# Cross-attention block with RoPE, capped logits and an NF4-quantized gated FFN

A Trainium2 kernel in Tile, and a series of changes to it. Each change is traced through the code, then its result is given.

The kernel projects keys, values and queries as three-pass float32r matmuls over high and low halves, applies rotary embedding, and spills keys and values to DRAM. A loop of 64 iterations then computes scores, capped exponentials, values and the output projection, adding into `acc`. Beside it the generator `quantize` rounds the FFN weights to NF4; `pump` resumes it by credit, and `store` and `end_store` carry its finished blocks and scales to `w12t_d` and `scale_d`. The gated FFN reads these blocks back and writes `acc` plus its result to `out`. Tile derives semaphores and slot waits from the traced accesses, under `tc.manual_schedule()`.

## The inputs

The reference program's inputs, by name, type and shape:

~~~text
x: float32 [8, 128, 512]
ctx_4096: float32 [8, 128, 512]
mask_1x1xSxS2_bk0: bool [1, 1, 128, 128]
L0_xattn_Wq: float32 [512, 4096]
L0_xattn_Wk: float32 [512, 1024]
L0_xattn_Wv: float32 [512, 1024]
L0_xattn_Wo: float32 [4096, 512]
L0_ffn_w1: float32 [1376, 512]
L0_ffn_w2: float32 [1376, 512]
L0_ffn_w3: float32 [512, 1376]
~~~

## The kernel

This version passes the check below.

~~~python
import math
from contextlib import ExitStack
import numpy as np
import concourse.bass as bass
import concourse.tile as tile
from concourse import mybir
from concourse.masks import make_identity
from concourse._compat import with_exitstack
F32 = mybir.dt.float32
F32R = mybir.dt.float32r
BF16 = mybir.dt.bfloat16
I32 = mybir.dt.int32
U8 = mybir.dt.uint8
AF = mybir.ActivationFunctionType
ALU = mybir.AluOpType
AX = mybir.AxisListType
P = 128
B, T, D = 8, 128, 512
NH, NKV, HD = 32, 8, 128
G = NH // NKV
H = 1376
KT = D // P
NHT = (H + P - 1) // P
EPS = 1e-5
ATTN_MULT = 0.08838834764831845
CAP = 30.0
BLK = 64
NG = 44
NF4 = np.array(
    [-1.0, -0.6961928009986877, -0.5250730514526367, -0.39491748809814453,
     -0.28444138169288635, -0.18477343022823334, -0.09105003625154495, 0.0,
     0.07958029955625534, 0.16093020141124725, 0.24611230194568634,
     0.33791524171829224, 0.44070982933044434, 0.5626170039176941,
     0.7229568362236023, 1.0], dtype=np.float32)
BOUNDS = (NF4[:-1] + NF4[1:]) * np.float32(0.5)
BIG = 2.0 ** 100
NEG = [i for i in range(15) if NF4[i] < 0]
POS = [i for i in range(15) if NF4[i + 1] > 0]
def tables():
    e = np.arange(0, HD, 2, dtype=np.float32)
    inv = (np.float32(1.0) / np.float32(10000.0) ** (e / np.float32(HD))).astype(np.float32)
    phase = np.arange(T, dtype=np.float32)[:, None] * inv[None, :]
    phase = np.tile(phase, (1, 2)).T
    cos, sin = np.cos(phase).astype(np.float32), np.sin(phase).astype(np.float32)
    sgn = sin.copy()
    sgn[:HD // 2] *= -1
    bias = np.array([np.nextafter(BOUNDS[i], np.float32(np.inf)) if i in NEG else -BOUNDS[i]
                     for i in range(15)] + [0], dtype=np.float32) * np.float32(BIG)
    return (np.ascontiguousarray(np.stack([cos, sgn], axis=1)),
            np.ascontiguousarray(np.broadcast_to(bias, (P, 16))))
@with_exitstack
def block_kernel(ctx: ExitStack, tc: tile.TileContext, x, ctxt, mask, wq, wk, wv, wo, w1, w2, w3, w12t, w3_t,
                 rope_tab, nf_bias, out):
    nc = tc.nc
    V, S, Q, E = nc.vector, nc.scalar, nc.gpsimd, nc.tensor
    cp = ctx.enter_context(tc.tile_pool(name="const", bufs=1))
    dram = ctx.enter_context(tc.tile_pool(name="dram", bufs=1, space=bass.MemoryType.DRAM))
    ps = ctx.enter_context(tc.tile_pool(name="ps", bufs=2, space=bass.MemoryType.PSUM))
    tp = ctx.enter_context(tc.tile_pool(name="tp", bufs=2))
    nf = ctx.enter_context(tc.tile_pool(name="nf", bufs=2))
    xp = ctx.enter_context(tc.tile_pool(name="xp", bufs=2))
    ctx.enter_context(tc.manual_schedule())
    def bank(tag, name):
        shape = [P, 1024 if tag == "pv" else 512]
        return ps.tile(shape, F32, tag=tag, name=name, bufs=2 if tag == "q" else 1)[:, :512]
    w12t_d = dram.tile([NHT, 2, P, 2, KT, P], F32, name="w12t_d")
    kr_d = dram.tile([NKV, 2, P, 512], F32, name="kr_d")
    v_d = dram.tile([NKV, P, B, HD], F32, name="v_d")
    scale_d = dram.tile([2, 2, 8, NHT * P], F32, name="scale_d")
    scale3_d = dram.tile([2, NG + 2, 4, P], F32, name="scale3_d")
    ident = cp.tile([P, P], F32, name="ident")
    make_identity(nc, ident)
    warm = bank("pv", "warm")
    for k in range(15):
        E.transpose(warm[:, k % 4 * P:(k % 4 + 1) * P], ident, ident)
    tab = cp.tile([P, 2, T], F32, name="tab")
    bias = cp.tile([P, 16], F32, name="bias")
    acc = [cp.tile([P, D], F32, name=f"acc{b}") for b in range(B)]
    def rsqrt(v, y, n, name, E=V):
        i = tp.tile([P, n], I32, tag="rs_i", name=f"i_{name}")
        t = tp.tile([P, n], F32, tag="rs_t", name=f"t_{name}")
        V.tensor_single_scalar(i, v.bitcast(I32), 1, op=ALU.logical_shift_right)
        V.tensor_scalar(y.bitcast(I32), i, -1.0, float(0x5F3759DF), ALU.mult, ALU.add)
        for _ in range(3):
            E.tensor_tensor(t, y, y, ALU.mult)
            if E is V:
                E.scalar_tensor_tensor(t, t, -0.5, v, ALU.mult, ALU.mult)
                E.scalar_tensor_tensor(y, t, 1.5, y, ALU.add, ALU.mult)
            else:
                E.tensor_tensor(t, t, v, ALU.mult)
                E.tensor_scalar(t, t, -0.5, 1.5, ALU.mult, ALU.add)
                E.tensor_tensor(y, y, t, ALU.mult)
    def rsqrt_apart(v, y, n, name):
        p = ps.tile([P, 1024], F32, tag="c", name=f"rp_{name}", bufs=1)
        i, r = p[:, :n].bitcast(I32), p[:, 512:512 + n]
        t = tp.tile([P, n], F32, tag="rs_t", name=f"t_{name}")
        V.tensor_single_scalar(i, v.bitcast(I32), 1, op=ALU.logical_shift_right)
        V.tensor_scalar(r.bitcast(I32), i, -1.0, float(0x5F3759DF), ALU.mult, ALU.add)
        for k in range(3):
            V.tensor_tensor(t, v, r, ALU.mult)
            V.scalar_tensor_tensor(t, t, -0.5, r, ALU.mult, ALU.mult)
            V.scalar_tensor_tensor(y if k == 2 else r, t, 1.5, r, ALU.add, ALU.mult)
    class LayerNorm:
        def __init__(self, bs, name):
            self.bs, self.name = list(bs), name
            self.mv = tp.tile([P, len(self.bs), 2], F32, tag="ln_mv", name=f"mv_{name}")
        def sums(self, b):
            st = tp.tile([P, 6], F32, tag="ln_st", name=f"st_{self.name}_{b}")
            V.bn_stats(st, acc[b])
            V.bn_aggr(self.mv[:, self.bs.index(b)], st)
        def finish(self, engine=V, apart=False):
            n = len(self.bs)
            self.y = tp.tile([P, n], F32, tag="ln_y", name=f"y_{self.name}")
            v = tp.tile([P, n], F32, tag="ln_v", name=f"v_{self.name}")
            if apart:
                S.activation(v, self.mv[:, :, 1], AF.Copy, bias=EPS)
                rsqrt_apart(v, self.y, n, self.name)
                return
            V.tensor_single_scalar(v, self.mv[:, :, 1], EPS, op=ALU.add)
            rsqrt(v, self.y, n, self.name, engine)
        def rows(self, b, tag="xn"):
            i = self.bs.index(b)
            xn = tp.tile([P, D], F32, tag=tag, name=f"xn_{self.name}_{b}")
            V.tensor_scalar(xn, acc[b], self.mv[:, i, 0:1], self.y[:, i:i + 1], ALU.subtract, ALU.mult)
            return xn
    def split(hi, lo, src, engine):
        S.copy(hi, src)
        engine.tensor_tensor(lo, src, hi, ALU.subtract)
    def transposed(hi, lo, src, name, tag):
        pt = bank(tag, f"pt_{name}")
        for k in range(KT):
            E.transpose(pt[:, k * P:(k + 1) * P], src[:, k * P:(k + 1) * P], ident)
        return lambda: split(hi, lo, pt.rearrange("p (k t) -> p k t", k=KT), V)
    def product(out, pairs, start=True, stop=True):
        n = len(pairs)
        for i, ((ah, al), (bh, bl)) in enumerate(pairs):
            for j, (a, b) in enumerate([(ah, bl), (ah, bh), (al, bh)]):
                E.matmul(out, a, b, start=start and i + j == 0, stop=stop and i == n - 1 and j == 2)
    def scales(a, r, w):
        V.tensor_reduce(a, blocks(w), AX.X, ALU.max, apply_absolute_value=True)
        Q.tensor_single_scalar(r, a, 2.0 ** -126, op=ALU.max)
        return lambda: V.reciprocal(r, r)
    def blocks(ap):
        return ap.rearrange("p (b k) -> p b k", k=BLK)
    class Unit:
        p = P
        def tile(self, tag, name, dtype=F32, bufs=2):
            return nf.tile([P, 1024], dtype, tag=tag, name=f"{name}_{self.name}", bufs=bufs)[:self.p, :self.n]
        def bound(self, i):
            m = self.tile("nf_m", f"nm_{i}", BF16, 3)
            up = i in POS
            S.activation(m, self.w, AF.Relu, bias=bias[:self.p, i:i + 1], scale=BIG if up else -BIG)
            step = float(NF4[i + 1] - NF4[i])
            if i == NEG[-1]:
                self.c = ps.tile([P, 1024], F32, tag="c", name=f"nc_{self.name}", bufs=1)[:self.p, :self.n]
                V.tensor_single_scalar(self.c, m, step, op=ALU.min)
            else:
                V.scalar_tensor_tensor(self.c, m, step, self.c, ALU.min,
                                       ALU.subtract if i == POS[0] else ALU.add)
        def normalize(self):
            Q.tensor_tensor(self.w, self.w, self.s, ALU.mult)
        def begin(self):
            self.s = self.scale(0)
    class Down(Unit):
        def __init__(self, h0, h1):
            self.name, self.tiles = f"w3_{h0}", range(h0 // P, (h1 + P - 1) // P)
            self.p, self.n = min(P, h1 - h0), len(self.tiles) * D
        def part(self, t, h):
            i = h - self.tiles[0]
            return t[:, i * D:(i + 1) * D]
        def scale(self, t):
            s = self.tile("nf_s", f"s{t}")
            for h in self.tiles:
                g = 1 + h * P // 32
                src = scale3_d[t, g:g + self.p // 32].rearrange("g e p -> g (e p)")
                for j in range(self.p // 32):
                    nc.sync.dma_start(self.part(s, h)[j * 32:(j + 1) * 32], src[j:j + 1].to_broadcast([32, D]))
            return s
        def load(self):
            self.w = self.tile("nf_w", "w")
            for h in self.tiles:
                nc.sync.dma_start(self.part(self.w, h), w3_t[h * P:h * P + self.p])
            self.s = self.scale(1)
        def finish(self):
            V.tensor_tensor(self.w, self.c, self.s, ALU.mult)
            for h in self.tiles:
                fresh.append(lambda tag, h=h: self.store(h))
        def store(self, h):
            pool, tag, bufs = (f1, "w3t", 8) if h < 8 else (nf, "nf_t", 2) if h < 10 else (xp, "wide", 2)
            t = w3t[h] = pool.tile([P, 2, KT, P], F32R, tag=tag, name=f"w3t_{h}", bufs=bufs)
            own = t.rearrange("p i k c -> p i (k c)")[:self.p].rearrange("p i (c e) -> p i e c", e=4)
            split(own[:, 0], own[:, 1], self.part(self.w, h).rearrange("p (e c) -> p e c", e=4), Q)
    class Up(Unit):
        def __init__(self, js, start, r):
            self.name, self.js, self.start, self.r = f"w12_{js[0]}_{start}", js, start, r
            self.n = len(js) * KT * r
        def parts(self, t):
            n = KT * self.r
            return [(j, t[:, i * n:(i + 1) * n].rearrange("p (k h) -> p k h", k=KT)) for i, j in enumerate(self.js)]
        def scale(self, t):
            s = self.tile("nf_s", f"s{t}")
            for j, part in self.parts(s):
                for half in range(2):
                    src = scale_d[t, j, half::2, self.start:self.start + self.r]
                    nc.sync.dma_start(part[half * BLK:(half + 1) * BLK],
                                      src.unsqueeze(0).to_broadcast([BLK, KT, self.r]))
            return s
        def load(self):
            self.w = self.tile("nf_w", "w")
            n = min(H - self.start, self.r)
            if n < self.r:
                Q.memset(self.w, 0.0)
            for j, part in self.parts(self.w):
                nc.sync.dma_start(part[:, :, :n],
                                  w12t[j].rearrange("k p h -> p k h")[:, :, self.start:self.start + n])
            self.s = self.scale(1)
        def finish(self):
            V.tensor_tensor(self.w, self.c, self.s, ALU.mult)
            for j, part in self.parts(self.w):
                for i in range(self.r // P):
                    fresh.append(lambda tag, h=self.start // P + i, j=j, src=part[:, :, i * P:(i + 1) * P]:
                                 self.store(h, j, src))
        def store(self, h, j, src):
            t = nf.tile([P, 2, KT, P], F32R, tag="nf_t", name=f"dqt_{h}_{j}")
            split(t[:, 0], t[:, 1], src, Q)
            nc.sync.dma_start(w12t_d[h, j], t.bitcast(F32))
    class Scales:
        def __init__(self, h):
            self.h = h
        def load(self):
            self.w = nf.tile([P, 2 * D], F32, tag="nf_t", name=f"ws_{self.h}")
            rows = slice(self.h * P, min(H, self.h * P + P))
            n = rows.stop - rows.start
            if n < P:
                Q.memset(self.w, 0.0)
            for j, w in enumerate((w1, w2)):
                nc.sync.dma_start(self.w[:n, j * D:(j + 1) * D], w[rows])
        def find(self):
            self.s = nf.tile([P, 2, 16], F32, tag="nf_ar", name=f"ar_{self.h}")
            last = scales(self.s[:, 0], self.s[:, 1], self.w)
            def later():
                last()
                fresh.append(self.turn)
            return later
        def turn(self, tag):
            pt = bank(tag, f"pt_ar_{self.h}")[:2 * 16, :P]
            E.transpose(pt, self.s.rearrange("p t b -> p (t b)"), ident)
            def later():
                t = nf.tile([2 * 16, P], F32, tag="nf_st", name=f"art_{self.h}", bufs=1)
                S.copy(t, pt)
                nc.sync.dma_start(scale_d.rearrange("t j b h -> (t j b) h")[:, self.h * P:(self.h + 1) * P], t)
            stored.append(later)
    class Scales3:
        nb = 4 * H // BLK
        s = cp.tile([P, 2, nb], F32, name="ar3")
        def __init__(self, u):
            self.u, self.cols = u, slice(u * 1024, min(4 * H, u * 1024 + 1024))
        def load(self):
            self.w = nf.tile([P, 2 * D], F32, tag="nf_t", name=f"ws3_{self.u}")[:, :self.cols.stop - self.cols.start]
            nc.sync.dma_start(self.w, w3.rearrange("(p e) h -> p (e h)", e=4)[:, self.cols])
        def find(self):
            own = slice(self.cols.start // BLK, self.cols.stop // BLK)
            last = scales(self.s[:, 0, own], self.s[:, 1, own], self.w)
            def later():
                last()
                if self.cols.stop == 4 * H:
                    fresh.append(self.turn)
            return later
        def turn(self, tag):
            pt = bank(tag, "pt_ar3").rearrange("b (t p) -> b t p", p=P)[:self.nb, :2]
            for t in range(2):
                E.transpose(pt[:, t], self.s[:, t], ident)
            def later():
                art = nf.tile([self.nb, 2, P], F32, tag="nf_t", name="art3")
                S.copy(art, pt)
                half = self.nb // 4 + 1
                for e in range(4):
                    first = (0, 21, 43, 64)[e]
                    g = 1 - e % 2
                    for t in range(2):
                        nc.sync.dma_start(
                            scale3_d[t, g:g + 2 * half, e].rearrange("(b g) p -> b g p", g=2),
                            art[first:first + half, t].unsqueeze(1).to_broadcast([half, 2, P]))
            stored.append(later)
    fresh, to_store, stored = [], [], []
    ups = [Up((j,), h * P, 2 * P) for h in range(0, NHT - 1, 2) for j in range(2)] + [Up((0, 1), (NHT - 1) * P, P)]
    units = ups + [Down(h, min(H, h + 2 * P)) for h in range(0, H, 2 * P)]
    both = [Scales(h) for h in range(NHT)]
    found = {0: [(6, both[2]), (12, both[3])]}
    found.update({i: [(12, both[3 + i])] for i in range(1, 8)})
    for i in range(6):
        found.setdefault(3 + i, []).append((14, Scales3(i)))
    def quantize():
        invert = None
        for i, u in enumerate(units):
            for k, b in enumerate(NEG[::-1] + POS):
                u.bound(b)
                if invert:
                    invert()
                    invert = None
                for when, s in found.get(i, ()):
                    if k == when - 4:
                        s.load()
                    if k == when:
                        yield 1
                        invert = s.find()
                if k == 2:
                    u.begin()
                if i + 1 < len(units):
                    if k == (6 if isinstance(units[i + 1], Down) else 10):
                        units[i + 1].load()
                    if k == 13:
                        units[i + 1].normalize()
                yield u.n / 1024
                if k == 14:
                    u.finish()
                    yield u.n / 1024
    credit = [0]
    stream = quantize()
    def pump(n):
        credit[0] += n
        while credit[0] > 0:
            credit[0] -= next(stream, n + credit[0])
    def store(tag="s"):
        if to_store:
            to_store.pop(0)(tag)
        to_store.extend(fresh)
        fresh.clear()
    def end_store():
        if stored:
            stored.pop()()
    def wide(name, pool=xp):
        return pool.tile([P, 2, KT, 512], F32R, tag="wide", name=name)
    wp = ctx.enter_context(tc.tile_pool(name="wp", bufs=2))
    a1 = ctx.enter_context(tc.tile_pool(name="a1", bufs=1))
    with ExitStack() as c1:
        xT = [wide(f"xT_{i}") for i in range(2)]
        cq = a1.tile([P, 2, T], F32, name="cq")
        mt = a1.tile([P, T], F32, name="mt")
        qr = []
        raw_pool = []
        early, again = list(acc), acc[:4]
        def stage(src, shape, name):
            if early or again:
                raw = (early or again).pop(0)
            else:
                raw = raw_pool[-1].tile([P, 512], F32, tag="raw", name=f"raw_{name}", bufs=3 if len(raw_pool) > 1 else 4)
            if len(shape) == 3:
                raw = raw[:, :shape[1] * shape[2]].rearrange("p (k n) -> p k n", k=shape[1])
            nc.sync.dma_start(raw, src)
            return raw
        def columns(w, h, name):
            raw = stage(w[h], [P, KT, HD], name)
            t = wp.tile([P, 2, KT, HD], F32R, tag="wq", name=name, bufs=6)
            return t, lambda: split(t[:, 0], t[:, 1], raw, V if name == "wk_3" else Q)
        def halves(name):
            return tp.tile([P, 2, 4, T], F32, tag="cs", name=f"cs_{name}")
        def rope(dst, src, table, name, engine):
            hd = HD // 2
            every = lambda ap: ap.unsqueeze(1).to_broadcast([P, 4, T])
            src4 = src.rearrange("p (b t) -> p b t", t=T)
            cs = halves(name)
            c, s = cs[:, 0], cs[:, 1]
            S.copy(s[:hd], src4[hd:])
            S.copy(s[hd:], src4[:hd])
            V.tensor_tensor(c, src4, every(table[:, 0]), ALU.mult)
            Q.tensor_tensor(s, s, every(table[:, 1]), ALU.mult)
            return lambda: engine.tensor_tensor(dst, c, s, ALU.add)
        def rope_swapped(src, table, name):
            hd = HD // 2
            cs = halves(name)
            V.tensor_tensor(cs, src.rearrange("p (b t) -> p b t", t=T).unsqueeze(1).to_broadcast([P, 2, 4, T]),
                            table.unsqueeze(2).to_broadcast([P, 2, 4, T]), ALU.mult)
            full = tp.tile([P, 4, T], F32, tag="xn", name=f"full_{name}")
            nc.sync.dma_start(full[:hd], cs[hd:, 1])
            nc.sync.dma_start(full[hd:], cs[:hd, 1])
            def add():
                Q.tensor_tensor(full, cs[:, 0], full, ALU.subtract)
                return full
            return add
        wqt, todo = {}, {}
        def load_q(kv, g):
            wqt[kv, g], todo["q", kv, g] = columns(wq, kv * G + g, f"wq_{kv}_{g}")
        def of_head(u, g):
            if not qr:
                qr.extend(a1.tile([P, 4, 4, T], F32R, tag="qr", name=f"qr_{j}", bufs=2) for j in range(2))
            return [t[:, g] if u % 2 else t[:, :, g] for t in qr]
        def of_batch(u, bb):
            return [t[:, :, bb] if u % 2 else t[:, bb] for t in qr]
        def q_proj(u, g):
            kv, half = divmod(u, 2)
            pq = bank("q", f"pq_{u}_{g}")
            w, t = wqt[kv, g], xT[half]
            product(pq, [((w[:, 0, k], w[:, 1, k]), (t[:, 0, k], t[:, 1, k])) for k in range(KT)])
            if u:
                return lambda: rope_swapped(pq, cq, f"q{u}_{g}")
            def later():
                full = tp.tile([P, 4, T], F32, tag="xn", name=f"full_{g}")
                add = rope(full, pq, cq, f"q0_{g}", V)
                def last():
                    add()
                    split(*of_head(0, g), full, V)
                return last
            return later
        with ExitStack() as c3:
            kv1 = c3.enter_context(tc.tile_pool(name="kv1", bufs=2))
            raw_pool.append(kv1)
            kv1.tile([P, 32], F32, name="apart_1", bufs=1)
            cT = [kv1.tile([P, KT, B * T], F32R, name=f"cT_{i}", bufs=1) for i in range(2)]
            wkt, wvt = {}, {}
            vs = a1.tile([P, 4, 4, HD], F32, tag="qr", name="vs", bufs=2)
            def load_c(half, k):
                cols = slice(half * 512, half * 512 + 512)
                raw = stage(ctxt[k * P:(k + 1) * P, cols], [P, 512], f"c_{half}_{k}")
                return lambda: split(cT[0][:, k, cols], cT[1][:, k, cols], raw, V)
            def load_v(j, k):
                raw = stage(wv[k * P:(k + 1) * P, j * 512:(j + 1) * 512], [P, 512], f"wv_{j}_{k}")
                if (j, k // 2) not in wvt:
                    wvt[j, k // 2] = kv1.tile([P, 2, 2, 512], F32R, tag="wv", name=f"wv_{j}_{k}", bufs=3)
                t = wvt[j, k // 2]
                return lambda: split(t[:, 0, k % 2], t[:, 1, k % 2], raw, (V, Q)[j])
            def load_k3(k, _):
                raw = stage(wk[:3, :, k].rearrange("v p c -> p v c"), [P, 3, HD], f"wk3_{k}")
                for kv in range(3):
                    if k == 0:
                        wkt[kv] = wp.tile([P, 2, KT, HD], F32R, tag="wq", name=f"wk_{kv}", bufs=6)
                def later():
                    for kv in range(3):
                        S.copy(wkt[kv][:, 0, k], raw[:, kv])
                    for kv in range(3):
                        V.tensor_tensor(wkt[kv][:, 1, k], raw[:, kv], wkt[kv][:, 0, k], ALU.subtract)
                return later
            def load_k(kv, _):
                wkt[kv], later = columns(wk, kv, f"wk_{kv}")
                return later
            def load_first_q(g, _):
                load_q(0, g)
                return todo["q", 0, g]
            three = []
            def k_three(half):
                cols = slice(half * 512, half * 512 + 512)
                if half == 0:
                    pks = [bank(tag, f"pk_{kv}_0") for kv, tag in enumerate(("q", "q", "wo"))]
                else:
                    pc = ps.tile([P, 1024], F32, tag="c", name="pk_01_1", bufs=1)
                    pks = [pc[:, :512], pc[:, 512:], bank("s", "pk_2_1")]
                for k in range(KT):
                    steps = [(kv, i) for i in range(3) for kv in range(3)]
                    if half or k == KT - 1:
                        steps.sort()
                    for kv, i in steps:
                        a, b = ((0, 0), (0, 1), (1, 0))[i]
                        E.matmul(pks[kv], wkt[kv][:, a, k], cT[b][:, k, cols], start=k + i == 0,
                                 stop=(k, i) == (KT - 1, 2))
                three.extend(pks)
            def k_proj(kv, half):
                if kv < 3:
                    if kv == 0:
                        k_three(half)
                    pk = three.pop(0)
                else:
                    cols = slice(half * 512, half * 512 + 512)
                    pk = bank("wo" if (kv, half) == (6, 1) else "q", f"pk_{kv}_{half}")
                    w = wkt[kv]
                    product(pk, [((w[:, 0, k], w[:, 1, k]), (cT[0][:, k, cols], cT[1][:, k, cols])) for k in range(KT)])
                def later():
                    kr = kv1.tile([P, 512], F32, tag="kr", name=f"kr_{kv}_{half}")
                    add = rope(kr.rearrange("p (b t) -> p b t", t=T), pk, tab, f"k{kv}_{half}",
                               V if kv < 3 else Q)
                    def last():
                        add()
                        nc.sync.dma_start(kr_d[kv, half], kr)
                    return last
                return later
            def v_proj(j, b):
                own = slice(b * T, b * T + T)
                pv = bank(("pv", "wo")[b % 2], f"pvp_{j}_{b}")
                product(pv, [((cT[0][:, k, own], cT[1][:, k, own]),
                              (wvt[j, k // 2][:, 0, k % 2], wvt[j, k // 2][:, 1, k % 2])) for k in range(KT)])
                def later():
                    v = vs[:, b % 4]
                    S.copy(v, pv.rearrange("p (a d) -> p a d", a=4))
                    return lambda: nc.sync.dma_start(
                        v_d[4 * j:4 * j + 4, :, b, :].rearrange("a p d -> p a d"), v)
                return later
            mk8 = a1.tile([P, T], U8, name="mk8")
            def masks():
                mf = tp.tile([P, P], F32, tag="xn", name="mf")
                V.tensor_copy(mf, mk8)
                ones = tp.tile([P, P], F32, tag="xn", name="ones")
                Q.memset(ones, 1.0)
                some = tp.tile([P, T], F32, tag="t_some", name="some", bufs=1)
                def turn():
                    pm = bank("s", "pm")
                    E.transpose(pm[:, :T], mf, ident)
                    V.tensor_copy(mt, pm[:, :T])
                def count():
                    pa = bank("s", "pa")
                    E.matmul(pa[:, :T], ones, mt, start=True, stop=True)
                    V.tensor_single_scalar(some, pa[:, :T], 1.0, op=ALU.min)
                    V.tensor_tensor(cq, tab, some.unsqueeze(1).to_broadcast([P, 2, T]), ALU.mult)
                    V.tensor_scalar(some, some, -1.0, 1.0, ALU.mult, ALU.add)
                    V.tensor_tensor(mt, mt, some, ALU.max)
                steps.extend([turn, count])
            def normal(b):
                own = slice(b % 4 * T, b % 4 * T + T)
                return transposed(xT[b // 4][:, 0, :, own], xT[b // 4][:, 1, :, own], xn.pop(b), f"x{b}", "s")
            tiles = [("k", 0, 0), ("k", 1, 0), ("k", 2, 0), ("k", 0, 1), ("k", 1, 1), ("k", 2, 1),
                     ("v", 0, 0), ("v", 0, 1), ("k", 3, 0), ("v", 0, 2), ("k", 3, 1), ("v", 0, 3),
                     ("k", 4, 0), ("v", 0, 4), ("k", 4, 1), ("v", 0, 5), ("k", 5, 0), ("v", 0, 6),
                     ("k", 5, 1), ("v", 0, 7), ("k", 6, 0), ("k", 6, 1), ("k", 7, 0), ("v", 1, 0),
                     ("v", 1, 1), ("k", 7, 1)] + [("v", 1, b) for b in range(2, B)] + [("q", 0, g) for g in range(G)]
            make = {"k": k_proj, "v": v_proj, "q": q_proj}
            plan = [[] for _ in range(len(tiles) + 1)]
            def load_tab(*_):
                nc.sync.dma_start(tab, rope_tab)
                return lambda: None
            load = {"t": load_tab, "w": load_k3, "k": load_k, "c": load_c, "v": load_v, "q": load_first_q}
            loads = [(-1, what, *own) for k in range(KT) for what, own in (("c", (0, k)), ("w", (k, 0)))]
            loads += [(-1, "t", 0, 0)] + [(n, "c", 1, k) for k, n in enumerate((0, 0, 1, 2))]
            loads += [(2 + k // 2, "v", 0, k) for k in range(KT)] + [(5, "k", 3, 0), (9, "k", 4, 0)]
            loads += [(12, "k", 5, 0), (15, "k", 6, 0), (17, "v", 1, 0), (18, "v", 1, 1), (19, "k", 7, 0)]
            loads += [(20, "v", 1, 2), (21, "v", 1, 3)] + [(24 + 2 * g, "q", g, 0) for g in range(G)]
            ready = []
            def advance(n):
                while True:
                    while loads and (early or len(ready) < 4) and loads[0][0] < n + 7:
                        when, what, i, j = loads.pop(0)
                        ready.append((when, load[what](i, j)))
                    if not ready or ready[0][0] > n:
                        return
                    ready.pop(0)[1]()
            plan[2] += [lambda: nc.sync.dma_start(bias, nf_bias), both[0].load]
            plan[1] += [lambda: nc.sync.dma_start(mk8, mask)]
            plan[4] += [both[1].load]
            inverts = []
            plan[6] += [lambda: inverts.append(both[0].find())]
            plan[7] += [lambda: inverts.pop()()]
            plan[8] += [lambda: inverts.append(both[1].find())]
            plan[9] += [lambda: inverts.pop()()]
            plan[12] += [units[0].load]
            plan[14] += [units[0].normalize]
            for b in range(B):
                plan[2 + b].append(lambda b=b: nc.sync.dma_start(acc[b], x[b]))
            ln = LayerNorm(range(B), "x")
            xn, turned = {}, {}
            advance(-1)
            for b in range(B):
                plan[10 + (b + 1) // 2].append(lambda b=b: ln.sums(b))
                plan[18 + 2 * b].append(lambda b=b: xn.update({b: ln.rows(b)}))
                plan[19 + 2 * b].append(lambda b=b: turned.update({b: normal(b)}))
                plan[20 + 2 * b].append(lambda b=b: turned[b]())
            steps = []
            plan[6].append(masks)
            plan[9].append(lambda: steps.pop(0)())
            plan[13].append(lambda: steps.pop(0)())
            plan[15].append(lambda: ln.finish(apart=True))
            evac, last = None, None
            for n, (what, i, j) in enumerate(tiles):
                if n == 4:
                    last()
                    last = None
                done = evac() if evac else None
                evac = make[what](i, j)
                if last:
                    last()
                last = done
                advance(n)
                end_store()
                for f in plan[n]:
                    f()
                if 9 <= n < 19:
                    store()
                if n >= 33:
                    store("wo")
                if n >= 15 and n != 17:
                    pump(2 if n in (24, 28) else 1)
            last()
            evac()()
            for f in plan[len(tiles)]:
                f()
        at = c1.enter_context(tc.tile_pool(name="at", bufs=2))
        raw_pool.append(at)
        wot, krt, vt, em, aT, ad = {}, {}, {}, {}, {}, {}
        def load_o(kv, g):
            h = kv * G + g
            raw = stage(wo[h * HD:(h + 1) * HD], [P, D], f"wo_{kv}_{g}")
            t = wot[kv, g] = at.tile([P, 2, D], F32R, tag="wo", name=f"wo_{kv}_{g}", bufs=8)
            todo["o", kv, g] = lambda: split(t[:, 0], t[:, 1], raw, Q if kv or g > 1 else V)
        def load_key(kv, half):
            raw = stage(kr_d[kv, half], [P, 512], f"kr_{kv}_{half}")
            t = krt[kv, half] = at.tile([P, 2, 512], F32R, tag="kr", name=f"krt_{kv}_{half}", bufs=2)
            todo["k", kv, half] = lambda: split(t[:, 0], t[:, 1], raw, Q if kv else V)
        def load_kv(kv):
            vt[kv] = at.tile([P, B, HD + 1], F32, tag="v", name=f"vt_{kv}")
            nc.sync.dma_start(vt[kv][:, :, :HD], v_d[kv])
            Q.memset(vt[kv][:, :, HD:], 1.0)
        def where(i):
            u, bb = divmod(i, 4)
            return u, u // 2, (u % 2) * 4 + bb, bb
        def scores(i):
            u, kv, b, bb = where(i)
            pl = bank("s", f"pl_{i}")
            k = krt[kv, u % 2][:, :, bb * T:(bb + 1) * T]
            product(pl.rearrange("p (g t) -> p g t", t=T), [((k[:, 0], k[:, 1]), of_batch(u, bb))])
            th = at.tile([P, 512], F32, tag="th", name=f"th_{i}", bufs=3)
            S.activation(th, pl, AF.Tanh, scale=ATTN_MULT / CAP)
            S.activation(th, th, AF.Exp, scale=CAP)
            em[i] = th.rearrange("p (g t) -> p g t", g=G)
            Q.tensor_tensor(em[i], em[i], mt.unsqueeze(1).to_broadcast([P, G, T]), ALU.mult)
        def values(i):
            u, kv, b, bb = where(i)
            ad[i] = at.tile([P, G, HD], F32, tag="ad", name=f"ad_{i}")
            pv = ps.tile([P, G, 256], F32, tag="pv", name=f"pv_{i}", bufs=1)
            for g in range(G):
                E.matmul(pv[:, g, :HD + 1], em[i][:, g], vt[kv][:, b], start=True, stop=True)
            rs = tp.tile([P, G], F32, tag="rs", name=f"rs_{i}")
            V.reciprocal(rs.unsqueeze(2), pv[:, :, HD:HD + 1])
            V.tensor_tensor(ad[i], pv[:, :, :HD], rs.unsqueeze(2).to_broadcast([P, G, HD]), ALU.mult)
        def turn(i):
            aT[i] = at.tile([P, 2, G, T], F32R, tag="aT", name=f"aT_{i}")
            transposed(aT[i][:, 0], aT[i][:, 1], ad[i].rearrange("p g d -> p (g d)"), f"a{i}", "q")()
        def project(i):
            u, kv, b, bb = where(i)
            po = bank("wo", f"po_{i}")
            product(po, [((aT[i][:, 0, g], aT[i][:, 1, g]), (wot[kv, g][:, 0], wot[kv, g][:, 1]))
                         for g in range(G)])
            V.tensor_tensor(acc[b], acc[b], po, ALU.add)
        load_kv(0)
        early.extend(at.tile([P, 512], F32, tag="th", name=f"raw_{name}", bufs=3) for name in ("kr_0", "wo_0"))
        load_key(0, 0)
        todo["k", 0, 0]()
        for g in range(G):
            load_o(0, g)
        end_store()
        N = 2 * NKV * 4
        xT2 = {}
        def normal2(b, xn, tag):
            if b % 4 == 0:
                xT2[b // 4] = wide(f"xT2_{b // 4}")
            t = xT2[b // 4]
            own = slice(b % 4 * T, b % 4 * T + T)
            return transposed(t[:, 0, :, own], t[:, 1, :, own], xn, f"y{b}", tag)
        w12, hT, ups = {}, {}, []
        def load_w12(h):
            w12[h] = [wp.tile([P, 2, KT, P], F32R, tag="wq", name=f"w12_{h}_{j}", bufs=6) for j in range(2)]
            for j in range(2):
                if h < 3:
                    nc.sync.dma_start(w12[h][j].bitcast(F32), w12t_d[h, j])
                else:
                    nc.gpsimd.dma_start(w12[h][j], w12t_d[h, j])
        def gate_up(half, h, pool=None, between=None):
            t = xT2[half]
            pg, pu = bank("q", f"pg_{half}_{h}"), bank(("pv", "wo")[len(ups) % 2], f"pu_{half}_{h}")
            ups.append(h)
            def one(w, p):
                product(p, [((w[:, 0, k], w[:, 1, k]), (t[:, 0, k], t[:, 1, k])) for k in range(KT)])
            one(w12[h][0], pg)
            if between:
                between()
            one(w12[h][1], pu)
            if h % 4 == 0:
                shape, name = [P, min(4, NHT - h), 512], f"hT_{half}_{h}"
                if h == 0:
                    hT[half, 0] = a1.tile(shape, F32, tag="qr", name=name, bufs=2)
                else:
                    hT[half, h // 4] = pool.tile(shape, F32, tag="hT", name=name, bufs=4)
            def later():
                sg = (at if half + h == 0 else tp).tile([P, 512], F32, tag="th" if half + h == 0 else "cs",
                                                        name=f"sg_{half}_{h}", bufs=3 if half + h == 0 else 2)
                S.activation(sg, pg, AF.Silu)
                V.tensor_tensor(hT[half, h // 4][:, h % 4], sg, pu, ALU.mult)
            return later
        adds, whole = [], []
        due = {1: [("o", 0, g) for g in range(G)]}
        xn = {}
        def turned(ks, tags):
            for f in [normal2(k, xn[k], tag) for k, tag in zip(ks, tags)]:
                f()
        for i in range(N):
            u, kv, b, bb = where(i)
            s8 = i % 8
            tiles = {0: (0, 1), 1: (2,), 2: (3,), 3: ()}.get(i, (bb,)) if u + 1 < 2 * NKV else ()
            adds += [f() for f in [q_proj(u + 1, g) for g in tiles]]
            if kv + 1 < NKV:
                if s8 == 2:
                    load_kv(kv + 1)
                if s8 < 4:
                    load_q(kv + 1, s8)
                else:
                    load_o(kv + 1, s8 - 4)
                due.setdefault(i + (2 if i < 4 else 1), []).append(("q" if s8 < 4 else "o", kv + 1, s8 % 4))
            if s8 == (0 if kv else 2):
                load_key(kv, 1)
                due.setdefault(i + 1, []).append(("k", kv, 1))
            if s8 == 4 and kv + 1 < NKV:
                load_key(kv + 1, 0)
                due.setdefault(i + 1, []).append(("k", kv + 1, 0))
            if i == 1:
                todo[due[1].pop(0)]()
            if whole:
                *own, full = whole.pop(0)
                split(*of_head(*own), full, Q)
            if i > 3:
                store()
                end_store()
            pump(1.5 if 3 < i < 58 else 1 if i == 58 else 0.5 if i == 3 else 0)
            if 0 <= i - 3:
                project(i - 3)
            if i in (59, 61):
                ln = LayerNorm((i - 59, i - 58), f"y{i - 59}")
            if 0 <= i - 2:
                turn(i - 2)
            if 59 <= i < 63:
                ln.sums(i - 59)
            if 0 <= i - 1:
                values(i - 1)
            if i == 1:
                todo[due[1].pop(0)]()
            if adds:
                whole.append((u + 1, bb, adds.pop(0)()))
            scores(i)
            if i == 61:
                xn.update({k: pair.rows(k, "xn") for k in (0, 1)})
            pump(1.65 if 3 < i < 58 else 2 if i == 58 else 2.65 if i == 3 else 0)
            if i == 62:
                turned((0, 1), "qq")
            if i in (60, 62):
                ln.finish(Q)
                pair = ln
            for k in due.pop(i, ()):
                todo[k]()
            if i >= 61:
                load_w12(i - 61)
        xn.update({k: pair.rows(k, "cs") for k in (2, 3)})
        project(N - 3)
        turned((2,), "s")
        turn(N - 2)
        values(N - 1)
        turned((3,), "q")
        ln = LayerNorm((4, 5), "y1")
        ln.sums(4)
        ln.sums(5)
        project(N - 2)
        turn(N - 1)
        ln.finish()
        xn.update({k: ln.rows(k) for k in (4, 5)})
        ln = LayerNorm((6, 7), "y2")
        ln.sums(6)
        evac = gate_up(0, 0, between=lambda: project(N - 1))
        ln.sums(7)
        turned((4, 5), ("s", "wo"))
        ln.finish()
        xn.update({k: ln.rows(k, "cs") for k in (6, 7)})
        evac()
        evac = gate_up(0, 1)
        turned((6, 7), ("s", "pv"))
    f1 = ctx.enter_context(tc.tile_pool(name="f1", bufs=2))
    f1.tile([P, 32], F32, name="apart_2", bufs=1)
    w3t, hs = {}, {}
    last_hs, last_at = [(6, 0), (6, 1), (7, 0), (7, 1)], []
    def split_h(b, i):
        n = min(4, NHT - 4 * i)
        if (b, i) in last_hs:
            w = last_hs.index((b, i))
            if not last_at:
                last_at.append(wide("hs_67"))
            t = hs[b, i] = last_at[0][:, :, :, w * P:(w + 1) * P]
        else:
            t = hs[b, i] = wp.tile([P, 2, KT, P], F32R, tag="wq", name=f"hs_{b}_{i}", bufs=6)
        split(t[:, 0, :n], t[:, 1, :n], hT[b // 4, i][:, :, b % 4 * T:b % 4 * T + T], V)
    order = [(0, 2), (1, 0), (1, 1), (1, 2)] + [(half, h) for h in range(3, NHT) for half in range(2)]
    most = [(b, i) for b in range(6) for i in range(2)]
    down = most + [(b, 2) for b in (4, 0, 1, 2, 3, 5)] + [(b, i) for b in range(6, B) for i in range(3)]
    to_split = [k for k in down if k not in last_hs]
    last = len(order) - 1
    w12_at = {1: 3, 2: 4, 5: 5, 7: 6, 9: 7, 11: 8, 13: 9, 15: 10}
    for n, (half, h) in enumerate(order):
        evac()
        evac = gate_up(half, h, f1)
        pump((3.6 if n < last - 3 else 2.6) if n > 0 else 0)
        store()
        if n in w12_at:
            load_w12(w12_at[n])
        if n >= last - 3:
            split_h(*to_split.pop(0))
    evac()
    pv = ps.tile([P, 1024], F32, tag="pv", name="pd_45", bufs=1)
    pd = [bank("q", "pd_0"), bank("q", "pd_1"), bank("s", "pd_2"), bank("wo", "pd_3"), pv[:, :512], pv[:, 512:]]
    pairs = {}
    for b, i in down:
        if to_split:
            split_h(*to_split.pop(0))
        if i == 2 and b < 4:
            split_h(*last_hs[b])
        mine = pairs.setdefault(b, [])
        for h in range(4 * i, min(NHT, 4 * i + 4)):
            m = min(P, H - h * P)
            t, s = w3t[h].rearrange("p i k c -> p i (k c)"), hs[b, i]
            mine.append(((s[:m, 0, h % 4], s[:m, 1, h % 4]), (t[:m, 0], t[:m, 1])))
        if (b, i) in most:
            if i == 1:
                product(pd[b], mine, stop=False)
                mine.clear()
            pump(2)
            store()
        elif i == 2:
            o = f1.tile([P, D], F32, tag="o", name=f"o_{b}", bufs=4)
            parts = 2 if b == B - 1 else 1
            for j in range(parts):
                own = slice(j * D // parts, (j + 1) * D // parts)
                to = pd[b] if b < 6 else bank(("q", "q", "s")[b - 6 + j], f"pd_{b}_{j}")
                product(to[:, own], [(s, (th[:, own], tl[:, own])) for s, (th, tl) in mine], start=b >= 6)
                V.tensor_tensor(o[:, own], acc[b][:, own], to[:, own], ALU.add)
                nc.sync.dma_start(out[b][:, own], o[:, own])
_INS = ["x", "ctx_4096", "mask_1x1xSxS2_bk0", "L0_xattn_Wq", "L0_xattn_Wk", "L0_xattn_Wv",
        "L0_xattn_Wo", "L0_ffn_w1", "L0_ffn_w2", "L0_ffn_w3"]
def laid_out(name, a):
    if a.dtype == np.bool_:
        return a.reshape(a.shape[-2:])
    if name == "ctx_4096":
        return np.ascontiguousarray(a.reshape(B * T, D).T)
    if name in ("L0_xattn_Wq", "L0_xattn_Wk"):
        return np.ascontiguousarray(a.reshape(KT, P, -1, HD).transpose(2, 1, 0, 3))
    return a
def kernel(**inputs):
    import concourse.bacc as bacc
    from concourse.bass_utils import run_bass_kernel_spmd
    nc = bacc.Bacc("TRN2", target_bir_lowering=False, num_devices=1)
    arrays, args = {}, []
    for name in _INS:
        arrays[f"in_{name}"] = laid_out(name, np.ascontiguousarray(inputs[name]))
    arrays["in_w12t"] = np.stack([np.asarray(inputs[f"L0_ffn_w{j}"]).T.reshape(KT, P, H) for j in (1, 2)])
    arrays["in_w3t"] = np.asarray(inputs["L0_ffn_w3"]).reshape(P, 4, H).transpose(2, 1, 0).reshape(H, D)
    arrays["in_rope"], arrays["in_bias"] = tables()
    for name, a in arrays.items():
        args.append(nc.dram_tensor(name, a.shape, mybir.dt.from_np(a.dtype), kind="ExternalInput").ap())
    args.append(nc.dram_tensor("out", (B, T, D), F32, kind="ExternalOutput").ap())
    with tile.TileContext(nc) as tc:
        block_kernel(tc, *args)
    r = run_bass_kernel_spmd(nc, [arrays], core_ids=[0])
    return r.results[0]["out"]
~~~

## The check

Each version is built for the chip and then run in the instruction-level simulator with its race detector on. The run must end, and the outputs must be finite and agree with the reference within bounds. A version can fail by a data race (a PSUM bank conflict among them), a semaphore race, a deadlock, NaN or inf, wrong values, a read of memory that it has not written, or a refusal by the build. The simulator fills memory that was never written with NaN and refuses most reads of bytes that still belong to an earlier tile. Tile gives a tile its slot at its first write; tiles of one tag take their slots in the order in which the code first writes them, while other ready work may be reordered; a deadlock over slots is found when the kernel is built.

## Change 1, to the kernel above

~~~diff
--- before.py
+++ after.py
@@ -186,6 +186,7 @@
             for h in self.tiles:
                 fresh.append(lambda tag, h=h: self.store(h))
         def store(self, h):
+            leave()
             pool, tag, bufs = (f1, "w3t", 8) if h < 8 else (nf, "nf_t", 2) if h < 10 else (xp, "wide", 2)
             t = w3t[h] = pool.tile([P, 2, KT, P], F32R, tag=tag, name=f"w3t_{h}", bufs=bufs)
             own = t.rearrange("p i k c -> p i (k c)")[:self.p].rearrange("p i (c e) -> p i e c", e=4)
@@ -208,9 +209,9 @@
         def load(self):
             self.w = self.tile("nf_w", "w")
             n = min(H - self.start, self.r)
-            if n < self.r:
-                Q.memset(self.w, 0.0)
             for j, part in self.parts(self.w):
+                if n < self.r:
+                    Q.memset(part[:, :, n:], 0.0)
                 nc.sync.dma_start(part[:, :, :n],
                                   w12t[j].rearrange("k p h -> p k h")[:, :, self.start:self.start + n])
             self.s = self.scale(1)
@@ -221,18 +222,20 @@
                     fresh.append(lambda tag, h=self.start // P + i, j=j, src=part[:, :, i * P:(i + 1) * P]:
                                  self.store(h, j, src))
         def store(self, h, j, src):
+            leave()
             t = nf.tile([P, 2, KT, P], F32R, tag="nf_t", name=f"dqt_{h}_{j}")
             split(t[:, 0], t[:, 1], src, Q)
-            nc.sync.dma_start(w12t_d[h, j], t.bitcast(F32))
+            leaving.append(lambda: nc.sync.dma_start(w12t_d[h, j], t.bitcast(F32)))
     class Scales:
         def __init__(self, h):
             self.h = h
         def load(self):
+            leave()
             self.w = nf.tile([P, 2 * D], F32, tag="nf_t", name=f"ws_{self.h}")
             rows = slice(self.h * P, min(H, self.h * P + P))
             n = rows.stop - rows.start
             if n < P:
-                Q.memset(self.w, 0.0)
+                Q.memset(self.w[n:], 0.0)
             for j, w in enumerate((w1, w2)):
                 nc.sync.dma_start(self.w[:n, j * D:(j + 1) * D], w[rows])
         def find(self):
@@ -256,6 +259,7 @@
         def __init__(self, u):
             self.u, self.cols = u, slice(u * 1024, min(4 * H, u * 1024 + 1024))
         def load(self):
+            leave()
             self.w = nf.tile([P, 2 * D], F32, tag="nf_t", name=f"ws3_{self.u}")[:, :self.cols.stop - self.cols.start]
             nc.sync.dma_start(self.w, w3.rearrange("(p e) h -> p (e h)", e=4)[:, self.cols])
         def find(self):
@@ -271,6 +275,7 @@
             for t in range(2):
                 E.transpose(pt[:, t], self.s[:, t], ident)
             def later():
+                leave()
                 art = nf.tile([self.nb, 2, P], F32, tag="nf_t", name="art3")
                 S.copy(art, pt)
                 half = self.nb // 4 + 1
@@ -282,7 +287,7 @@
                             scale3_d[t, g:g + 2 * half, e].rearrange("(b g) p -> b g p", g=2),
                             art[first:first + half, t].unsqueeze(1).to_broadcast([half, 2, P]))
             stored.append(later)
-    fresh, to_store, stored = [], [], []
+    fresh, to_store, stored, leaving = [], [], [], []
     ups = [Up((j,), h * P, 2 * P) for h in range(0, NHT - 1, 2) for j in range(2)] + [Up((0, 1), (NHT - 1) * P, P)]
     units = ups + [Down(h, min(H, h + 2 * P)) for h in range(0, H, 2 * P)]
     both = [Scales(h) for h in range(NHT)]
@@ -299,7 +304,7 @@
                     invert()
                     invert = None
                 for when, s in found.get(i, ()):
-                    if k == when - 4:
+                    if k == when - 3:
                         s.load()
                     if k == when:
                         yield 1
@@ -307,7 +312,7 @@
                 if k == 2:
                     u.begin()
                 if i + 1 < len(units):
-                    if k == (6 if isinstance(units[i + 1], Down) else 10):
+                    if k == (9 if i in (len(ups) - 1, len(ups)) else 6 if isinstance(units[i + 1], Down) else 10):
                         units[i + 1].load()
                     if k == 13:
                         units[i + 1].normalize()
@@ -329,6 +334,9 @@
     def end_store():
         if stored:
             stored.pop()()
+    def leave():
+        while leaving:
+            leaving.pop(0)()
     def wide(name, pool=xp):
         return pool.tile([P, 2, KT, 512], F32R, tag="wide", name=name)
     wp = ctx.enter_context(tc.tile_pool(name="wp", bufs=2))
@@ -378,7 +386,22 @@
                 Q.tensor_tensor(full, cs[:, 0], full, ALU.subtract)
                 return full
             return add
-        wqt, todo = {}, {}
+        def rope_in_place(dst, src, table, name):
+            hd = HD // 2
+            every = lambda ap: ap.unsqueeze(1).to_broadcast([P, 4, T])
+            src4 = src.rearrange("p (b t) -> p b t", t=T)
+            s = halves(name)[:, 1]
+            S.copy(s[:hd], src4[hd:])
+            S.copy(s[hd:], src4[:hd])
+            V.tensor_tensor(src4, src4, every(table[:, 0]), ALU.mult)
+            Q.tensor_tensor(s, s, every(table[:, 1]), ALU.mult)
+            def last():
+                hi, lo = dst
+                V.tensor_tensor(hi, src4, s, ALU.add)
+                V.tensor_tensor(src4, src4, s, ALU.add)
+                V.tensor_tensor(lo, src4, hi, ALU.subtract)
+            return last
+        wqt, todo, ending = {}, {}, []
         def load_q(kv, g):
             wqt[kv, g], todo["q", kv, g] = columns(wq, kv * G + g, f"wq_{kv}_{g}")
         def of_head(u, g):
@@ -728,6 +751,7 @@
             if i in (60, 62):
                 ln.finish(Q)
                 pair = ln
+            leave()
             for k in due.pop(i, ()):
                 todo[k]()
             if i >= 61:
~~~

The change collects the w12t_d writes of Up.store in `leaving` and issues them through leave(), narrows two memsets to the unloaded part, shifts some load steps, and adds rope_in_place, still uncalled. Two things are to be checked: whether every part of self.w that is read has been written, and whether each held write is issued before its nf_t slot is reused and before load_w12 reads that block.

`H` is 1376, so only the last Up, at `start` 1280 with `r` 128, has `n` = 96 below `r`. Its two parts get columns 0–95 by DMA and 96–127 from `Q.memset(part[:, :, n:], 0.0)`, and they tile all 1024 columns of `self.w`. The other ten load their full 256. For `Scales(10)` two DMAs fill partitions 0–95 and `self.w[n:]` covers the other 32. Nothing unwritten is read.

Tag `nf_t` has two slots and five writers: both `store` methods, both scale loads and `art3`. Each calls `leave()` before its tile, so `leaving` holds at most one write and issues it before the next `nf_t` tile.

Eleven Ups take 11·16 + 15 = 191 resumes of the stream. The projections pay 22, each iteration from `i` = 3 to 57 pays 3.15, and the first pump of `i` = 56 brings 190.45, which runs the last `finish`. Its two stores pop at 58 and 59, the loop's `leave()` issues them, and `load_w12(0)` follows at 61.

Verdict: it passes the check.

Result: the version passed the check.

## Change 2, on top of change 1

~~~diff
--- before.py
+++ after.py
@@ -219,7 +219,7 @@
             V.tensor_tensor(self.w, self.c, self.s, ALU.mult)
             for j, part in self.parts(self.w):
                 for i in range(self.r // P):
-                    fresh.append(lambda tag, h=self.start // P + i, j=j, src=part[:, :, i * P:(i + 1) * P]:
+                    to_store.append(lambda tag, h=self.start // P + i, j=j, src=part[:, :, i * P:(i + 1) * P]:
                                  self.store(h, j, src))
         def store(self, h, j, src):
             leave()
@@ -390,7 +390,7 @@
             hd = HD // 2
             every = lambda ap: ap.unsqueeze(1).to_broadcast([P, 4, T])
             src4 = src.rearrange("p (b t) -> p b t", t=T)
-            s = halves(name)[:, 1]
+            s = tp.tile([P, 4, T], F32, tag="xn", name=f"rs_{name}")
             S.copy(s[:hd], src4[hd:])
             S.copy(s[hd:], src4[:hd])
             V.tensor_tensor(src4, src4, every(table[:, 0]), ALU.mult)
@@ -412,19 +412,13 @@
             return [t[:, :, bb] if u % 2 else t[:, bb] for t in qr]
         def q_proj(u, g):
             kv, half = divmod(u, 2)
-            pq = bank("q", f"pq_{u}_{g}")
+            at_once = (u, g) == (0, G - 1)
+            pq = bank("pv" if at_once else "q", f"pq_{u}_{g}")
             w, t = wqt[kv, g], xT[half]
             product(pq, [((w[:, 0, k], w[:, 1, k]), (t[:, 0, k], t[:, 1, k])) for k in range(KT)])
-            if u:
-                return lambda: rope_swapped(pq, cq, f"q{u}_{g}")
-            def later():
-                full = tp.tile([P, 4, T], F32, tag="xn", name=f"full_{g}")
-                add = rope(full, pq, cq, f"q0_{g}", V)
-                def last():
-                    add()
-                    split(*of_head(0, g), full, V)
-                return last
-            return later
+            if at_once:
+                return lambda: rope_in_place(of_head(u, g), pq, cq, f"q{u}_{g}")
+            return lambda: rope_swapped(pq, cq, f"q{u}_{g}")
         with ExitStack() as c3:
             kv1 = c3.enter_context(tc.tile_pool(name="kv1", bufs=2))
             raw_pool.append(kv1)
@@ -533,7 +527,18 @@
                      ("k", 4, 0), ("v", 0, 4), ("k", 4, 1), ("v", 0, 5), ("k", 5, 0), ("v", 0, 6),
                      ("k", 5, 1), ("v", 0, 7), ("k", 6, 0), ("k", 6, 1), ("k", 7, 0), ("v", 1, 0),
                      ("v", 1, 1), ("k", 7, 1)] + [("v", 1, b) for b in range(2, B)] + [("q", 0, g) for g in range(G)]
-            make = {"k": k_proj, "v": v_proj, "q": q_proj}
+            def first_q(u, g):
+                evac = q_proj(u, g)
+                if g == G - 1:
+                    return evac
+                def later():
+                    add = evac()
+                    def last():
+                        full = add()
+                        tails.append(lambda: split(*of_head(u, g), full, Q if g == 0 else V))
+                    return last
+                return later
+            make = {"k": k_proj, "v": v_proj, "q": first_q}
             plan = [[] for _ in range(len(tiles) + 1)]
             def load_tab(*_):
                 nc.sync.dma_start(tab, rope_tab)
@@ -578,11 +583,14 @@
             plan[9].append(lambda: steps.pop(0)())
             plan[13].append(lambda: steps.pop(0)())
             plan[15].append(lambda: ln.finish(apart=True))
-            evac, last = None, None
+            evac, last, tails = None, None, []
             for n, (what, i, j) in enumerate(tiles):
                 if n == 4:
                     last()
                     last = None
+                for f in tails:
+                    f()
+                tails.clear()
                 done = evac() if evac else None
                 evac = make[what](i, j)
                 if last:
@@ -598,8 +606,7 @@
                     store("wo")
                 if n >= 15 and n != 17:
                     pump(2 if n in (24, 28) else 1)
-            last()
-            evac()()
+            ending += [evac(), last] + tails
             for f in plan[len(tiles)]:
                 f()
         at = c1.enter_context(tc.tile_pool(name="at", bufs=2))
@@ -653,6 +660,11 @@
         early.extend(at.tile([P, 512], F32, tag="th", name=f"raw_{name}", bufs=3) for name in ("kr_0", "wo_0"))
         load_key(0, 0)
         todo["k", 0, 0]()
+        at_once, add, behind = ending
+        add()
+        behind()
+        at_once()
+        tails.pop()()
         for g in range(G):
             load_o(0, g)
         end_store()
~~~

The change puts Up's stores straight into to_store, gives the first unit's last query head rope_in_place with an "xn" scratch tile, and moves the closing query steps behind load_key. Two things are to be checked: whether scale_d is written by Scales.turn before Up.scale reads it, and whether the "xn" slot that rs_q0_3 takes is released by work issued ahead of its first S.copy.

Unit 1 loads `units[2]` at the stream's 29th resume, reading the `scale_d` columns of `both[2]` and `both[3]`. Unit 0's stores now pop at n = 33 and 34, `both[2].turn` at 35, and `both[3].turn` at `i` = 4 with `end_store()` next. Resume 29 falls in the second pump of `i` = 4, so the write comes first.

Pool `tp` has two "xn" slots. At n = 35 the split of `full_q0_0` frees one and `full_q0_2` takes it beside `full_q0_1`. Then `ending += [evac(), last] + tails` calls `evac()`, whose `S.copy(s[:hd], src4[hd:])` first writes `rs_q0_3`. The split of `full_q0_1` lies uncalled in `tails`; the add of `full_q0_2` is the uncalled `last`.

Both splits are issued after `load_key(0, 0)`, each beginning with `S.copy(hi, src)`. By its name `tc.manual_schedule()` leaves ScalarE's instructions in the code's order, and the Trainium skill (PSUM — Partial Sum Buffer) calls its queue strict FIFO. The first copy waits for a slot that only splits whose copies stand behind it can free: a deadlock.

Verdict: it deadlocks.

Result: the version deadlocked.

~~~text
DeadlockException: Deadlock detected!
Tile rs_q0_3_1176 (needed by I-1177, InstTensorCopy from kernel.py::394) is waiting for a slot of tag 'xn' of pool 'tp' (bufs=2); all of that tag's slots are held by full_q0_1_1119, full_q0_2_1154.
If the tiles on a line above must be live at the same time, raise bufs= for their tag or give some of them another tag.
  line 875, in kernel: with tile.TileContext(nc) as tc:
~~~

## Change 3, on top of change 1

~~~diff
--- before.py
+++ after.py
@@ -219,7 +219,7 @@
             V.tensor_tensor(self.w, self.c, self.s, ALU.mult)
             for j, part in self.parts(self.w):
                 for i in range(self.r // P):
-                    fresh.append(lambda tag, h=self.start // P + i, j=j, src=part[:, :, i * P:(i + 1) * P]:
+                    to_store.append(lambda tag, h=self.start // P + i, j=j, src=part[:, :, i * P:(i + 1) * P]:
                                  self.store(h, j, src))
         def store(self, h, j, src):
             leave()
@@ -412,19 +412,13 @@
             return [t[:, :, bb] if u % 2 else t[:, bb] for t in qr]
         def q_proj(u, g):
             kv, half = divmod(u, 2)
-            pq = bank("q", f"pq_{u}_{g}")
+            at_once = (u, g) == (0, G - 1)
+            pq = bank("pv" if at_once else "q", f"pq_{u}_{g}")
             w, t = wqt[kv, g], xT[half]
             product(pq, [((w[:, 0, k], w[:, 1, k]), (t[:, 0, k], t[:, 1, k])) for k in range(KT)])
-            if u:
-                return lambda: rope_swapped(pq, cq, f"q{u}_{g}")
-            def later():
-                full = tp.tile([P, 4, T], F32, tag="xn", name=f"full_{g}")
-                add = rope(full, pq, cq, f"q0_{g}", V)
-                def last():
-                    add()
-                    split(*of_head(0, g), full, V)
-                return last
-            return later
+            if at_once:
+                return lambda: rope_in_place(of_head(u, g), pq, cq, f"q{u}_{g}")
+            return lambda: rope_swapped(pq, cq, f"q{u}_{g}")
         with ExitStack() as c3:
             kv1 = c3.enter_context(tc.tile_pool(name="kv1", bufs=2))
             raw_pool.append(kv1)
@@ -533,7 +527,18 @@
                      ("k", 4, 0), ("v", 0, 4), ("k", 4, 1), ("v", 0, 5), ("k", 5, 0), ("v", 0, 6),
                      ("k", 5, 1), ("v", 0, 7), ("k", 6, 0), ("k", 6, 1), ("k", 7, 0), ("v", 1, 0),
                      ("v", 1, 1), ("k", 7, 1)] + [("v", 1, b) for b in range(2, B)] + [("q", 0, g) for g in range(G)]
-            make = {"k": k_proj, "v": v_proj, "q": q_proj}
+            def first_q(u, g):
+                evac = q_proj(u, g)
+                if g == G - 1:
+                    return evac
+                def later():
+                    add = evac()
+                    def last():
+                        full = add()
+                        tails.append(lambda: split(*of_head(u, g), full, Q if g == 0 else V))
+                    return last
+                return later
+            make = {"k": k_proj, "v": v_proj, "q": first_q}
             plan = [[] for _ in range(len(tiles) + 1)]
             def load_tab(*_):
                 nc.sync.dma_start(tab, rope_tab)
@@ -578,11 +583,14 @@
             plan[9].append(lambda: steps.pop(0)())
             plan[13].append(lambda: steps.pop(0)())
             plan[15].append(lambda: ln.finish(apart=True))
-            evac, last = None, None
+            evac, last, tails = None, None, []
             for n, (what, i, j) in enumerate(tiles):
                 if n == 4:
                     last()
                     last = None
+                for f in tails:
+                    f()
+                tails.clear()
                 done = evac() if evac else None
                 evac = make[what](i, j)
                 if last:
@@ -598,8 +606,7 @@
                     store("wo")
                 if n >= 15 and n != 17:
                     pump(2 if n in (24, 28) else 1)
-            last()
-            evac()()
+            ending += [evac(), last] + tails
             for f in plan[len(tiles)]:
                 f()
         at = c1.enter_context(tc.tile_pool(name="at", bufs=2))
@@ -653,6 +660,11 @@
         early.extend(at.tile([P, 512], F32, tag="th", name=f"raw_{name}", bufs=3) for name in ("kr_0", "wo_0"))
         load_key(0, 0)
         todo["k", 0, 0]()
+        at_once, add, behind = ending
+        add()
+        behind()
+        at_once()
+        tails.pop()()
         for g in range(G):
             load_o(0, g)
         end_store()
~~~

The change puts Up's stores straight into to_store, sends the first unit's last query head through the "pv" bank and rope_in_place, with scratch from halves, and moves the closing query steps behind load_key. Two things are to be checked: whether the "cs" and "xn" slots taken at the end are released by work issued earlier, and whether Scales.turn writes scale_d before Up.scale reads it.

Tags "cs" and "xn" of `tp` have two slots each. After the last tile, `evac()` takes a "cs" tile for head 3. `cs_q0_2` holds one slot; the other held `cs_q0_1`, whose readers, two DMAs at n = 34 and the subtract at n = 35, are already issued. `rope_in_place` takes no "xn" tile, so `full_q0_1` and `full_q0_2` may keep both. Before `for i in range(N)`, `add()` ends `cs_q0_2`, `behind()` ends `full_q0_1`, `at_once()` ends head 3's scratch and `tails.pop()()` ends `full_q0_2`. The two `rope_swapped` calls of `i` = 0 find every slot released by earlier code.

Each Up pair needs an even and an odd `Scales`, the odd one turned later. Up stores now overtake the waiting turns. Turns of `both[3]`, `[5]`, `[7]`, `[9]` and `[10]` pop at `i` = 4, 13, 24, 36 and 41, each with `end_store()` next. The loads that read them fall at `i` = 4 (second pump, resume 29), 15, 27, 38 and 49. Each write of `scale_d` is traced before its read.

Verdict: it passes the check.

Result: the version passed the check.

## Change 4, on top of change 3

~~~diff
--- before.py
+++ after.py
@@ -186,7 +186,6 @@
             for h in self.tiles:
                 fresh.append(lambda tag, h=h: self.store(h))
         def store(self, h):
-            leave()
             pool, tag, bufs = (f1, "w3t", 8) if h < 8 else (nf, "nf_t", 2) if h < 10 else (xp, "wide", 2)
             t = w3t[h] = pool.tile([P, 2, KT, P], F32R, tag=tag, name=f"w3t_{h}", bufs=bufs)
             own = t.rearrange("p i k c -> p i (k c)")[:self.p].rearrange("p i (c e) -> p i e c", e=4)
@@ -219,10 +218,9 @@
             V.tensor_tensor(self.w, self.c, self.s, ALU.mult)
             for j, part in self.parts(self.w):
                 for i in range(self.r // P):
-                    to_store.append(lambda tag, h=self.start // P + i, j=j, src=part[:, :, i * P:(i + 1) * P]:
+                    fresh.append(lambda tag, h=self.start // P + i, j=j, src=part[:, :, i * P:(i + 1) * P]:
                                  self.store(h, j, src))
         def store(self, h, j, src):
-            leave()
             t = nf.tile([P, 2, KT, P], F32R, tag="nf_t", name=f"dqt_{h}_{j}")
             split(t[:, 0], t[:, 1], src, Q)
             leaving.append(lambda: nc.sync.dma_start(w12t_d[h, j], t.bitcast(F32)))
~~~

The change removes leave() from both store methods and has Up.finish append its stores to fresh again instead of to_store. Two things are to be checked: whether the remaining leave() calls issue every held w12t_d write before its nf_t slot is needed and before load_w12 reads the block, and whether each queued Up.store reads self.w before a later unit takes that nf_w slot.

`store()` runs once an iteration from `i` = 4, and each iteration then calls `leave()`, so at most one write is held. The tightest case is `i` = 38: `dqt_7_0` is stored, then resumes 134 and 136 load `ws_10` and `ws3_4` into the two `nf_t` slots. `Scales.load` calls `leave()` first, so the write of `dqt_7_0` precedes both loads; `ws_10` takes `dqt_6_0`'s slot and `ws3_4` takes `dqt_7_0`'s. The last stores pop at 58 and 59; `load_w12(0)` comes at 61.

Tag `nf_w` has two slots, so a unit's `self.w` is retaken by the load two units on. Units 1 to 8 pop their second store at the top of `i` = 10, 15, 20, 26, 32, 38, 43, 49; those loads run in pumps of 10, 15, 21, 27, 32, 38, 44, 49.

Unit 0's second store pops at `i` = 5, after `units[2].load` at resume 29 of `i` = 4. That load waits for the slot. The store's ScalarE and GpSimd work needs only `dqt_0_0`'s slot, whose write `Scales.load` issued at resume 28, ahead of the waiting load.

Unit 9's second store pops at `i` = 54. `ups` is rebound to `[]` before the loop, so `len(ups)` is 0 there and `units[11].load` runs at `k` = 6, resume 182, in `i` = 53. That load waits in the same way: `dqt_9_1` takes the slot of `art3`, whose DMAs were issued at `i` = 50, ahead of the waiting load.

Verdict: it passes the check.

Result: the version passed the check.
